# Attention tail and second half's output projection: scores of the last unit moved to other PSUM banks, projection split by contraction block, earlier statistics and expert-weight load

A Trainium2 kernel in raw Bass, reviewed for correctness before it was run.

## The reference

~~~python
import numpy as np
import jax
import jax.numpy as jnp
def _softmax(x, axis=-1):
    return jax.nn.softmax(x, axis=axis)
def _gelu(x):
    return jax.nn.gelu(x, approximate=True)
def _silu(x):
    return jax.nn.silu(x)
def _sigmoid(x):
    return jax.nn.sigmoid(x)
def _layernorm(x, axis=-1, eps=1e-05):
    m = jnp.mean(x, axis=axis, keepdims=True)
    v = jnp.var(x, axis=axis, keepdims=True)
    return (x - m) / jnp.sqrt(v + eps)
def _scatter_add(tgt, idx, src, axis=0):
    return tgt.at[idx].add(src)
def _segment_sum(src, seg, n):
    return jax.ops.segment_sum(src, seg, n)
kernel_name = 'mk_seq_preln_d1_jaxref_r8_412ad1'
def setup_inputs(seed: int=0):
    np.random.seed(seed)
    _w = jnp.asarray
    def _L0_attn_setup():
        import jax, jax.numpy as jnp
        import numpy as np
        HIDDEN = 256
        N_HEADS = 16
        HEAD_DIM = HIDDEN // N_HEADS
        def rotate_half(x):
            x1, x2 = jnp.split(x, 2, axis=-1)
            return jnp.concatenate([-x2, x1], axis=-1)
        key = jax.random.key(seed)
        k0, k1, k2, k3, k4 = jax.random.split(key, 5)
        B, S = (1, 256)
        scale = 1.0 / np.sqrt(HIDDEN)
        return {'hidden_states': jax.random.normal(k0, (B, S, HIDDEN), dtype=jnp.float32), 'Wq': jax.random.normal(k1, (HIDDEN, HIDDEN), dtype=jnp.float32) * scale, 'Wk': jax.random.normal(k2, (HIDDEN, HIDDEN), dtype=jnp.float32) * scale, 'Wv': jax.random.normal(k3, (HIDDEN, HIDDEN), dtype=jnp.float32) * scale, 'Wo': jax.random.normal(k4, (HIDDEN, HIDDEN), dtype=jnp.float32) * scale, 'gate': jnp.zeros((1, N_HEADS, 1, 1), dtype=jnp.float32)}
    _L0_attn_in = _L0_attn_setup()
    def _L0_ffn_setup():
        import jax, jax.numpy as jnp
        import numpy as np
        B, S, H, F, E, K = (2, 128, 256, 688, 8, 2)
        key = jax.random.key(seed)
        k0, k1, k2, k3, k4 = jax.random.split(key, 5)
        x = jax.random.normal(k0, (B, S, H), dtype=jnp.float32)
        router_w = jax.random.normal(k1, (E, H), dtype=jnp.float32) * 0.02
        gate_w = jax.random.normal(k2, (E, F, H), dtype=jnp.float32) * 0.02
        up_w = jax.random.normal(k3, (E, F, H), dtype=jnp.float32) * 0.02
        down_w = jax.random.normal(k4, (E, H, F), dtype=jnp.float32) * 0.02
        return {'x': x, 'router_w': router_w, 'gate_w': gate_w, 'up_w': up_w, 'down_w': down_w}
    _L0_ffn_in = _L0_ffn_setup()
    _d = {'L0_attn_hidden_states': _L0_attn_in['hidden_states'], 'L0_attn_Wq': _L0_attn_in['Wq'], 'L0_attn_Wk': _L0_attn_in['Wk'], 'L0_attn_Wv': _L0_attn_in['Wv'], 'L0_attn_Wo': _L0_attn_in['Wo'], 'L0_attn_gate': _L0_attn_in['gate'], 'L0_ffn_router_w': _L0_ffn_in['router_w'], 'L0_ffn_gate_w': _L0_ffn_in['gate_w'], 'L0_ffn_up_w': _L0_ffn_in['up_w'], 'L0_ffn_down_w': _L0_ffn_in['down_w']}
    _x0 = _d['L0_attn_hidden_states']
    _d['L0_attn_hidden_states'] = jax.random.normal(jax.random.fold_in(jax.random.key(seed), 1), (1, 1024, 256), dtype=_x0.dtype)
    del _x0
    return _d
def reference(L0_attn_hidden_states, L0_attn_Wq, L0_attn_Wk, L0_attn_Wv, L0_attn_Wo, L0_attn_gate, L0_ffn_router_w, L0_ffn_gate_w, L0_ffn_up_w, L0_ffn_down_w):
    def _L0_attn_ref(hidden_states, Wq, Wk, Wv, Wo, gate):
        import jax, jax.numpy as jnp
        import numpy as np
        HIDDEN = 256
        N_HEADS = 16
        HEAD_DIM = HIDDEN // N_HEADS
        def rotate_half(x):
            x1, x2 = jnp.split(x, 2, axis=-1)
            return jnp.concatenate([-x2, x1], axis=-1)
        B, S, H = hidden_states.shape
        q = hidden_states @ Wq.T
        k = hidden_states @ Wk.T
        v = hidden_states @ Wv.T
        inv_freq = 1.0 / 10000.0 ** (jnp.arange(0, H, 2, dtype=jnp.float32) / H)
        t = jnp.arange(S, dtype=jnp.float32)
        freqs = t[:, None] * inv_freq[None, :]
        emb = jnp.concatenate([freqs, freqs], axis=-1)[None]
        cos, sin = (jnp.cos(emb), jnp.sin(emb))
        q = q * cos + rotate_half(q) * sin
        k = k * cos + rotate_half(k) * sin
        def split_heads(x):
            return x.reshape(B, S, N_HEADS, HEAD_DIM).transpose(0, 2, 1, 3)
        q, k, v = (split_heads(q), split_heads(k), split_heads(v))
        k_feat = jax.nn.elu(k) + 1.0
        memory = jnp.einsum('bhsd,bhse->bhde', k_feat, v)
        norm_term = k_feat.sum(axis=2)
        q_feat = jax.nn.elu(q) + 1.0
        mem_out = jnp.einsum('bhsd,bhde->bhse', q_feat, memory)
        denom = jnp.einsum('bhsd,bhd->bhs', q_feat, norm_term)[..., None]
        mem_out = mem_out / denom
        scale = 1.0 / jnp.sqrt(jnp.float32(HEAD_DIM))
        scores = jnp.einsum('bhqd,bhkd->bhqk', q, k) * scale
        attn = jnp.einsum('bhqk,bhkd->bhqd', jax.nn.softmax(scores, axis=-1), v)
        g = jax.nn.sigmoid(gate)
        combined = g * mem_out + (1.0 - g) * attn
        combined = combined.transpose(0, 2, 1, 3).reshape(B, S, H)
        return combined @ Wo.T
    def _L0_ffn_ref(x, router_w, gate_w, up_w, down_w):
        import jax, jax.numpy as jnp
        import numpy as np
        B, S, H, F, E, K = (2, 128, 256, 688, 8, 2)
        b, s, h = x.shape
        xf = x.reshape(-1, h)
        logits = xf @ router_w.T
        top_v, top_i = jax.lax.top_k(logits, K)
        probs = jax.nn.softmax(top_v.astype(jnp.float32), axis=-1).astype(logits.dtype)
        combine = jnp.sum(jax.nn.one_hot(top_i, E, dtype=x.dtype) * probs[..., None], axis=1)
        g = jnp.einsum('th,efh->etf', xf, gate_w)
        u = jnp.einsum('th,efh->etf', xf, up_w)
        y = jnp.einsum('etf,ehf->eth', jax.nn.silu(g) * u, down_w)
        out = jnp.einsum('te,eth->th', combine, y)
        return out.reshape(b, s, h)
    x = L0_attn_hidden_states
    x = x + _L0_attn_ref(_layernorm(x, axis=-1), L0_attn_Wq, L0_attn_Wk, L0_attn_Wv, L0_attn_Wo, L0_attn_gate)
    x = x + _L0_ffn_ref(_layernorm(x, axis=-1), L0_ffn_router_w, L0_ffn_gate_w, L0_ffn_up_w, L0_ffn_down_w)
    return x
_drawn_inputs = setup_inputs
def setup_inputs(seed=0):
    import zlib
    import numpy as np
    out = dict(_drawn_inputs(seed))
    spreads = {'L0_attn_gate': (0.0, 0.8)}
    factors = {'L0_ffn_router_w': 3.276,
     'L0_ffn_gate_w': 2.879,
     'L0_ffn_up_w': 2.855,
     'L0_ffn_down_w': 2.86}
    for name, (base, spread) in spreads.items():
        noise = np.random.default_rng([zlib.crc32(name.encode()), seed]).standard_normal(out[name].shape)
        drawn = base * np.exp(spread * noise) if base else spread * noise
        out[name] = jnp.asarray(drawn.astype(out[name].dtype))
    for name, factor in factors.items():
        out[name] = (out[name] * factor).astype(out[name].dtype)
    return out
~~~

## The kernel before

This version passed the check below.

Parts that the change does not touch are left out, as marked.

~~~python
from contextlib import ExitStack
import concourse.bass as bass
from concourse import mybir
from concourse.alu_op_type import AluOpType as ALU
import numpy as np
ACT = mybir.ActivationFunctionType
F32, BF16, U32, I32 = mybir.dt.float32, mybir.dt.bfloat16, mybir.dt.uint32, mybir.dt.int32
AX = mybir.AxisListType
P = 128
T, H, NH = 1024, 256, 16
HD = H // NH
TT, HB = T // P, H // P
HALF = T // 2
E, F, K = 8, 688, 2
FB = [P, P, P, P, 88, 88]
FO = [sum(FB[:i]) for i in range(len(FB))]
FN = F // 2
NTILE = (K * T + E * (P - 1)) // P
PAIRS = (NTILE - 1) // 2
NSLOT = (E * T) + P
ROW = H + 2
EPS = 1e-5
NQ = NH // 4
UNITS = 2 * NQ
STEPS = 32
GROUPS = 6
QPART = [0, 0, 1, 1, 0, 2]
KPART = [0, 1, 0, 1, 2, 0]
SROWS = GROUPS * HD
LEAD = 44
PEEL = 11
C_ID, C_MASK, C_TRI, C_LTI, C_J, C_IOTA = 0, 128, 256, 384, 448, 512
C_EVEN = C_IOTA + E
C_ROW0 = C_EVEN + PAIRS
C_PAD = C_ROW0 + NTILE + 1
C_TOK = C_PAD + 1
C_LIST = C_TOK + TT
C_TAU = C_LIST + E
NCONST = C_TAU + (NTILE + 1) * E
def constants():
# ... lines 41 to 47 left out
    c[:, C_J:C_J + E * E] = np.tile(np.arange(T // P) * P, E)
# ... lines 49 to 58 left out
def block_kernel(nc, x_d, w_d, rope_d, const_d, gate_d, router_d, gu_d, dn_d, out_d):
    ctx = ExitStack()
    with ctx:
        WORDS = 53200
        mem = ctx.enter_context(nc.sbuf_tensor("mem", [P, WORDS], F32))
        psum = ctx.enter_context(nc.psum_tensor("psum", [P, 8, 512], F32))
# ... lines 65 to 74 left out
        G = 0
# ... lines 76 to 92 left out
        A = E * HB * 2 * F
# ... lines 94 to 176 left out
        parts_d = nc.dram_tensor("parts_d", [2, 3, H, T], BF16).ap()
        xg_d = nc.dram_tensor("xg_d", [NSLOT, ROW], F32).ap()
        sum_d = nc.dram_tensor("sum_d", [T + P, H], F32).ap()
        def sem(name):
            return ctx.enter_context(nc.semaphore(name))
# ... lines 182 to 206 left out
        combT_ps, combT_ready, wo_ps, x2_ready, xn2_ready, row_ready, xn2T_ps, xn2T_ready = (sem(n) for n in
            ("combT_ps", "combT_ready", "wo_ps", "x2_ready", "xn2_ready", "row_ready", "xn2T_ps", "xn2T_ready"))
        lg_ps, lg_read, top_ready, pexp_ready, chosen_ready, rank_ps, slot_ready, expert_ready = (sem(n) for n in
            ("lg_ps", "lg_read", "top_ready", "pexp_ready", "chosen_ready", "rank_ps", "slot_ready", "expert_ready"))
        sum_init, scattered = sem("sum_init"), sem("scattered")
        gu_in, dn_in = sem("gu_in"), sem("dn_in")
        xg_in = [sem("xg_in0"), sem("xg_in1")]
        xgT_ps, xgT_ready, gu_ps, silu_ready, hid_ready = (sem(n) for n in
# ... lines 215 to 218 left out
        QK_IDX = [(0, 0), (0, 1), (1, 0), (1, 1)]
# ... lines 220 to 224 left out
        ALL = STEPS * UNITS
        def attention(eng, steps):
            for t in range(PEEL):
                steps(0, t)
            with eng.Fori(0, NQ // 2) as i:
                for t in range(PEEL, 2 * STEPS + PEEL):
                    steps(i, t)
            for t in range(PEEL, NQ * STEPS):
                steps(NQ // 2, t)
        LW = P + 8
        LIN = [list(range(g, min(g + 3, HB * TT))) for g in range(0, HB * TT, 3)]
        LIN_BANK = [4, 5, 6, 7, 6, 7]
        def bank(hf, idx):
            return idx if hf else 7
        POST = {NQ * STEPS + n: w for n, w in {
            13: ("combT", 0), 14: ("copy", 0), 15: ("combT", 1), 16: ("copy", 1),
            18: ("wo", 0), 19: ("add", 0), 27: ("wo", 1), 28: ("add", 1), 31: ("norm", 0),
            STEPS + 12: ("xn2T", 2), STEPS + 13: ("copy", 2), STEPS + 14: ("xn2T", 3),
            STEPS + 15: ("copy", 3), STEPS + 17: ("logits", 0), STEPS + 18: ("choose", 0),
            STEPS + 20: ("top", 0), STEPS + 28: ("rank", 0), STEPS + 29: ("place", 0)}.items()}
        def place(i, t):
            return 2 * i + t // STEPS, t % STEPS, 2 * STEPS * i + t
        block = ctx.enter_context(nc.Block())
        @block.sync
        def _(sp):
            for i in range(4):
                sp.dma_start(x[:, 2 * i:2 * i + 2, :], x_v[:, 2 * i:2 * i + 2, :]).then_inc(x_in[i], 16)
                if i == 1:
                    sp.dma_start(const, const_d).then_inc(const_in, 16)
            sp.dma_start(wqkv[:, 1], w_d[:, 1]).then_inc(w_in[1], 16)
            sp.dma_start(wo, w_d[:, 3]).then_inc(wo_in, 16)
            sp.dma_start(router, router_d).then_inc(router_in, 16)
            def parts_out(i):
# ... lines 258 to 261 left out
            def k_stack(qd, done):
                for g in range(GROUPS):
                    src = parts_d[0, KPART[g]].rearrange("(q j r) t -> q r j t", j=4, r=HD)[qd]
                    sp.dma_start(kst[g * HD:(g + 1) * HD, qd], src).then_inc(done, 16)
            def q_stack(qd, hf, sl):
                for g in range(GROUPS):
                    src = parts_d[1, QPART[g]].rearrange("(q j r) t -> q r j t", j=4, r=HD)[qd]
                    sp.dma_start(qst[g * HD:(g + 1) * HD, sl], src[:, :, cols(hf)]).then_inc(q_in, 16)
            def max_rows(u, sl):
                sp.wait_ge(mT_ready, u + 1)
                for s in range(2):
                    dst = qst[SROWS + s:SROWS + s + 1, sl].rearrange("p j q -> p (j q)")
                    sp.dma_start(dst, mT[16 * s:16 * s + 16]).then_inc(mrow_in, 16)
            for i in range(3):
# ... lines 276 to 290 left out
            with sp.Fori(1, NQ + 1) as u:
                sp.wait_ge(exp_ready, STEPS * u)
                sp.wait_ge(q_in, 16 * GROUPS * (u + 3))
                q_stack(u - 1, 1, (u + 3) % 4)
# ... lines 295 to 301 left out
            sp.dma_start(sum_d[T:], x[:, 0]).then_inc(sum_init, 16)
            sp.wait_ge(scattered, 16 * K * TT)
            sp.wait_ge(expert_ready, 2)
            def load_xg(t, par):
# ... lines 306 to 321 left out
        def _(pool):
# ... lines 323 to 331 left out
            for i, (w, hf) in enumerate(QK_IDX):
                o, c = (kT, qT)[w], cols(hf)
                pool.wait_ge(rope_mul, i + 1)
                nc.gpsimd.tensor_tensor(o[:, 0, c], tmp[:, 0], tmp[:, 1], ALU.subtract)
                nc.gpsimd.tensor_tensor(o[:, 1, c], tmp[:, 2], tmp[:, 3], ALU.add).then_inc(rope_ready, 1)
            tv = tmp.rearrange("p (b h) c -> p b (h c)", b=HB)
            for i, dst in enumerate((kfeat, qfeat)):
                pool.wait_ge(relu_ready, i + 1)
                pool.wait_ge(nexp_ready, i + 1)
                if i == 1:
                    pool.wait_ge(v_ps, 4)
                nc.gpsimd.tensor_tensor(dst, relu, tv, ALU.add).then_inc(feat_ready, 1)
            def stage_v(u, sl, qd):
                c = qd % 2 * 4 * HD
# ... lines 346 to 350 left out
            pool.wait_ge(xg_set, 1)
            pool.wait_ge(lin_ps, len(LIN))
            for i in range(4):
                pool.wait_ge(part_out[i], 48)
            def fill(lo, hi):
                pool.dma_start(xg_d[lo:hi].rearrange("(n p) h -> p n h", p=P),
                               xn2[:, 0, 0:1].to_broadcast([P, (hi - lo) // P, ROW])).then_inc(xg_filled, 16)
            for e in range(E):
                for m in range(2):
                    pool.wait_ge(av_ps, 4 * (e - e % 2) + 2 * (e % 2) + m + 1)
                    if m == 0:
                        fill(e * T, (e + 1) * T)
                    elif e < E - 1:
                        pool.dma_start(gu[:, e], gu_d[:, e]).then_inc(gu_in, 16)
                    else:
                        fill(E * T, NSLOT)
                if e in (2, 4, 6):
                    u = e // 2 + 1
                    stage_v(u, u % 2, u % NQ)
            pool.wait_ge(av_ps, 8 * NQ)
            stage_v(NQ + 1, (NQ + 1) % 2, 1)
            def scatter(hf):
                pool.wait_ge(slot_ready, hf + 1)
# ... lines 374 to 378 left out
            reciprocal_root(slice(0, 4), 5)
            for u in (UNITS - 2, UNITS - 1):
                pool.wait_ge(av_ps, 8 * (u - 1))
                stage_v(u, u % 2, u % NQ)
            pool.wait_ge(xg_filled, 16 * (E + 1))
            scatter(0)
            pool.wait_ge(sct_ps, ALL)
            for c, (o, n) in enumerate(zip(FO, FB)):
                pool.dma_start(dn[0:n, c], dn_d[o:o + n]).then_inc(dn_in, 16)
            reciprocal_root(slice(4, 8), 6)
            scatter(1)
            pool.dma_start(gu[:, E - 1], gu_d[:, E - 1]).then_inc(gu_in, 16)
            pool.wait_ge(sum_init, 48)
            def add_y(t, par):
                pool.wait_ge(y_ready, t + 1)
                pool.sem_inc(y_taken, 1)
                pool.indirect_dma_start(
                    out=sum_d, out_offset=bass.IndirectOffsetOnAxis(ap=meta_y[:, par, 1:2], axis=0),
                    in_=yt[:, par], in_offset=None, compute_op=ALU.add).then_inc(y_added, 16)
                pool.wait_ge(y_added, 16 * t + 16)
            pool.wait_ge(expert_ready, 2)
# ... lines 400 to 406 left out
        def _(act):
# ... lines 408 to 411 left out
            act.wait_ge(gate_in, 16)
            nc.scalar.activation(gate_e, gate, ACT.Exp, scale=-1.0).then_inc(gexp_ready, 1)
            for hf in range(2):
                for b in range(HB):
                    act.wait_ge(xnT_ps, 2 * hf + b + 1)
                    nc.scalar.copy(xnT[:, b, cols(hf)], psum[:, 2 * hf + b]).then_inc(xnT_ready, 1)
            for i, (w, hf) in enumerate(QK_IDX):
                act.wait_ge(rope_ready, i + 1)
                nc.scalar.copy(parts[:, w, 0, :, cols(hf)], (kT, qT)[w][:, :, cols(hf)]).then_inc(hi_ready, 1)
                if i == 2:
                    act.wait_ge(v_ps, 2)
# ... lines 423 to 425 left out
                act.wait_ge(res_ready, i + 1)
                nc.scalar.copy(parts[:, w, 1, :, cols(hf)], resid[:, i % 2]).then_inc(mid_ready, 1)
                if i == 2:
                    act.wait_ge(v_ps, 4)
# ... lines 430 to 432 left out
            for i in range(2):
                act.wait_ge(rope_mul, 4) if i == 0 else act.wait_ge(feat_ready, 1)
                nc.scalar.activation(relu, (kT, qT)[i], ACT.Relu).then_inc(relu_ready, 1)
                act.wait_ge(neg_ready, i + 1)
                nc.scalar.activation(tmp, tmp, ACT.Exp).then_inc(nexp_ready, 1)
            for i in range(4):
                b, g = i // 2, i % 2
                act.wait_ge(kft_ps, i + 1)
                nc.scalar.copy(kfeat_tok[:, 4 * g:4 * g + 4, b * P:(b + 1) * P],
                               psum[:, 4 + i].rearrange("p (n c) -> p n c", n=4)).then_inc(kft_ready, 1)
            def turned_copy(hf, n):
                if n < 2:
                    act.wait_ge(combT_ps, 2 * hf + n + 1)
                    nc.scalar.copy(combT[:, n], psum[:, bank(hf, n)]).then_inc(combT_ready, 1)
                else:
                    act.wait_ge(xn2T_ps, 2 * hf + n - 1)
                    nc.scalar.copy(xn2T[:, n - 2], psum[:, bank(hf, n + 2)]).then_inc(xn2T_ready, 1)
            def second_exp(hf):
                act.wait_ge(top_ready, hf + 1)
                nc.scalar.activation(pw_e, pw_d, ACT.Exp).then_inc(pexp_ready, 1)
            def osb_copy(u, par):
                act.wait_ge(av_ps, 8 * u + 8)
                nc.scalar.copy(osb[:, par], psum[:, 6]).then_inc(osb_ready, 1)
            def steps(i, t):
                u, r, n = place(i, t)
                if t % 4 == 0 and t >= 8:
                    act.wait_ge(av_ps, 16 * i + t // 4 - 1)
                act.wait_ge(sct_ps, n + 1)
                nc.scalar.activation(prob[:, t % 8], psum[:, 4 + t % 2], ACT.Exp,
                                     scale=HD ** -0.5).then_inc(exp_ready, 1)
                if r == 3 and t > 3:
                    osb_copy(u - 1, (t // STEPS - 1) % 2)
                if isinstance(n, int) and n in POST:
                    f, k = POST[n]
                    if f == "copy":
                        turned_copy(0, k)
                    if f == "top":
                        second_exp(0)
            attention(act, steps)
            osb_copy(7, 1)
            turned_copy(1, 0)
            turned_copy(1, 1)
            turned_copy(1, 2)
            turned_copy(1, 3)
            second_exp(1)
            def silu(t, par):
                act.wait_ge(gu_ps, t + 1)
                nc.scalar.activation(act_g[:, par].rearrange("p (b c) -> p b c", b=2),
                                     psum[:, 0:2, 0:FN], ACT.Silu).then_inc(silu_ready, 1)
            def weigh(t, par):
# ... lines 483 to 496 left out
            weigh(2 * pairs, 0)
        @block.vector
        def _(dve):
            V = nc.vector
            chain = [0]
            def link(ins):
                chain[0] += 1
                ins.then_inc(dve_step, 1)
                dve.wait_ge(dve_step, chain[0])
            def moments(lo, hi):
                for n in range(lo, hi):
                    ins = V.bn_stats(stat[:, n], x[:, n])
                link(ins)
                for n in range(lo, hi):
                    ins = V.bn_aggr(mv[:, n], stat[:, n])
                link(ins)
                V.tensor_scalar(rstd[:, lo:hi], mv[:, lo:hi, 1], EPS, None, ALU.add).then_inc(var_ready, 1)
            def normalise(i):
                dve.wait_ge(rstd_ready, i + 1)
                for n in (2 * i, 2 * i + 1):
                    V.tensor_scalar(xn[:, n], x[:, n], mv[:, n, 0:1], rstd[:, n:n + 1],
                                    ALU.subtract, ALU.mult).then_inc(xn_ready, 1)
            two = float(np.array(0xBF80BF80, np.uint32).view(np.float32))
            V.memset(mem[SROWS:SROWS + 2, A:A + 2 * NQ * T], two).then_inc(kst_set, 1)
            for i in range(4):
                dve.wait_ge(x_in[i], 16)
                moments(2 * i, 2 * i + 2)
                if i:
                    normalise(i - 1)
            normalise(3)
            dve.wait_ge(const_in, 16)
            V.tensor_copy(ident_b, ident).then_inc(identb_ready, 1)
            V.tensor_copy(tri_b, const[:, C_TRI:C_TRI + P])
            V.memset(ones_b, 1.0)
            V.memset(xn2[:, 0, 0, 0:H + 1], 0.0)
            V.tensor_copy(xn2[:, 0, 0, H + 1:ROW].bitcast(U32), const[:, C_PAD:C_PAD + 1]).then_inc(xg_set, 1)
            dve.wait_ge(gexp_ready, 1)
            link(V.tensor_scalar(gate_1, gate_e, 1.0, None, ALU.add))
            link(V.reciprocal(gate, gate_1))
            for k in range(2):
                V.tensor_copy(gate_2[:, k], gate)
            link(V.tensor_tensor(omg, gate, gate_e, ALU.mult))
            dve.wait_ge(rope_in, 16)
            def split(i):
# ... lines 541 to 559 left out
            def score_side(i, t):
                u, s, _ = place(i, t)
                par, k, pair = t // STEPS % 2, s // 2, STEPS * i + t // 2
                if s % 2:
                    dve.wait_ge(sc_ps, pair + 1)
                    V.tensor_reduce(mx[:, par, k:k + 1], banks(2 * (k % 2), 2), AX.X, ALU.max).then_inc(max_ready, 1)
                if s == STEPS - 1:
                    dve.wait_ge(max_ready, pair + 1)
                    V.tensor_copy(mhl[:, 0], mx[:, par]).then_inc(mhl_ready, 1)
                    dve.wait_ge(mhl_ready, 2 * u + 1)
# ... lines 570 to 610 left out
            def mix(u, qd, hf):
                o = psum[:, 7].rearrange("p (b j c) -> p b j c", b=4, j=4)
                dve.wait_ge(oT_ps, u + 1)
                V.reciprocal(den_r, o[:, :, :, HD]).then_inc(oT_read, 1)
                dve.wait_ge(oT_read, 4 * u + 1)
                om = omg.rearrange("p (q j) -> p q j", q=NQ)[:, qd]
                V.tensor_tensor(den_g, den_r, om.unsqueeze(1).to_broadcast([P, 4, 4]), ALU.mult).then_inc(oT_read, 1)
                dve.wait_ge(oT_read, 4 * u + 2)
                dst = comb.rearrange("p n (q c) -> p q n c", q=NQ)[:, qd]
                V.tensor_tensor(dst.rearrange("p n (j c) -> p n j c", c=HD), o[:, :, :, 0:HD],
                                den_g.unsqueeze(3).to_broadcast([P, 4, 4, HD]), ALU.mult).then_inc(oT_read, 1)
                dve.wait_ge(oT_read, 4 * u + 3)
                src = lin[:, 4 * hf:4 * hf + 4].rearrange("p n (q c) -> p q n c", q=NQ)[:, qd]
                V.tensor_tensor(dst, dst, src, ALU.add).then_inc(oT_read, 1)
            def add_x(hf, n):
                dve.wait_ge(wo_ps, 2 * hf + n + 1)
                c = slice(4 * hf + 2 * n, 4 * hf + 2 * n + 2)
                V.tensor_tensor(x[:, c], x[:, c], psum[:, bank(hf, 2 + n)].rearrange("p (n c) -> p n c", n=2),
                                ALU.add).then_inc(x2_ready, 1)
                dve.wait_ge(x2_ready, 2 * hf + n + 1)
            def second_norm(hf):
                dve.wait_ge(rstd_ready, 5 + hf)
                if hf:
                    dve.wait_ge(scattered, 16 * K * 4)
                else:
                    dve.wait_ge(xg_filled, 16 * (E + 1))
                for n in range(4):
                    m = 4 * hf + n
                    for k in range(K):
                        V.tensor_scalar(xn2[:, n, k, 0:H], x[:, m], mv[:, m, 0:1], rstd[:, m:m + 1],
                                        ALU.subtract, ALU.mult).then_inc(xn2_ready, 1)
            def choose(hf):
                dve.wait_ge(lg_ps, hf + 1)
                V.tensor_copy(lg, psum[:, bank(hf, 6), 0:4 * E].rearrange("p (n e) -> p n e", e=E)).then_inc(lg_read, 1)
                dve.wait_ge(lg_read, hf + 1)
                for n in range(4):
                    ins = V.max(top[:, n], lg[:, n])
                link(ins)
                V.tensor_tensor(pw_d, top[:, :, 1], top[:, :, 0], ALU.subtract).then_inc(top_ready, 1)
                for n in range(4):
                    ins = V.max_index(topi[:, n], top[:, n], lg[:, n])
                link(ins)
                link(V.tensor_copy(topf, topi[:, :, 0:K]))
                iota = const[:, C_IOTA:C_IOTA + E].unsqueeze(1).to_broadcast([P, 4, E])
                for k in range(K):
                    ins = V.tensor_tensor(onehot[:, k], topf[:, :, k:k + 1].to_broadcast([P, 4, E]), iota, ALU.is_equal)
                link(ins)
                V.tensor_tensor(chosen[:, 4 * hf:4 * hf + 4], onehot[:, 0], onehot[:, 1], ALU.add).then_inc(chosen_ready, 1)
            def place_rows(hf):
                dve.wait_ge(pexp_ready, hf + 1)
                link(V.tensor_scalar(pw_s, pw_e, 1.0, None, ALU.add))
                link(V.reciprocal(xn2[:, :, 0, H], pw_s))
                V.tensor_tensor(xn2[:, :, 1, H], xn2[:, :, 0, H], pw_e, ALU.mult)
                for k in range(K):
                    V.tensor_copy(xn2[:, :, k, H + 1].bitcast(U32), const[:, C_TOK + 4 * hf:C_TOK + 4 * hf + 4])
                dve.wait_ge(rank_ps, hf + 1)
                link(V.tensor_tensor(pos, psum[:, bank(hf, 7), 0:4 * E].rearrange("p (n e) -> p n e", e=E),
                                     const[:, C_LIST:C_LIST + E].unsqueeze(1).to_broadcast([P, 4, E]), ALU.add))
                for k in range(K):
                    ins = V.tensor_tensor(sel[:, k], onehot[:, k], pos, ALU.mult)
                link(ins)
                link(V.tensor_reduce(slot_f, sel, AX.X, ALU.add))
                V.tensor_copy(slot[:, hf], slot_f).then_inc(slot_ready, 1)
            def steps(i, t):
                u, r, n = place(i, t)
                if t in (2, 4):
                    lin_scale(3 + t // 2)
                if not (isinstance(n, int) and n + LEAD >= ALL):
                    score_side(i, t + LEAD)
                elif n + LEAD == ALL + 5:
                    max_turned(UNITS - 1)
                if r == 10 and t > 10:
                    unit = u - 1
                    mix(unit, (u + 3) % NQ, 0 if not isinstance(n, int) or unit < NQ else 1)
                if isinstance(n, int) and n in POST:
                    f, k = POST[n]
                    if f == "add":
                        add_x(0, k)
                        if k == 1:
                            moments(0, 4)
                    if f == "norm":
                        second_norm(0)
                    if f == "choose":
                        choose(0)
                    if f == "place":
                        place_rows(0)
            attention(dve, steps)
            mix(UNITS - 1, NQ - 1, 1)
            add_x(1, 0)
            add_x(1, 1)
            moments(4, 8)
            second_norm(1)
            choose(1)
            place_rows(1)
            link(V.tensor_copy(cnt, psum[:, 5, 0:E]))
            link(V.tensor_tensor(cmp, cnt.unsqueeze(2).to_broadcast([P, E, E]),
                                 const[:, C_J:C_J + E * E].rearrange("p (e j) -> p e j", e=E), ALU.is_gt))
            link(V.tensor_reduce(tiles, cmp, AX.X, ALU.add))
            link(V.tensor_tensor(cmp, tiles.unsqueeze(1).to_broadcast([P, E, E]),
                                 const[:, C_LTI:C_LTI + E * E].rearrange("p (e j) -> p e j", e=E), ALU.mult))
            link(V.tensor_reduce(cum, cmp, AX.X, ALU.add))
            link(V.tensor_tensor(even, cum[:, E - 1:E].to_broadcast([P, PAIRS]), const[:, C_EVEN:C_EVEN + PAIRS], ALU.is_ge))
            link(V.tensor_reduce(pairs_f, even, AX.X, ALU.add))
            V.tensor_copy(pairs_i, pairs_f)
            link(V.tensor_tensor(tau, cum.unsqueeze(1).to_broadcast([P, NTILE + 1, E]),
                                 const[:, C_TAU:].rearrange("p (n e) -> p n e", e=E), ALU.is_le))
            V.tensor_reduce(ex_f, tau, AX.X, ALU.add)
            link(V.tensor_tensor(tau_n, tau, tiles.unsqueeze(1).to_broadcast([P, NTILE + 1, E]), ALU.mult))
            link(V.tensor_reduce(ex_n, tau_n, AX.X, ALU.add))
            V.tensor_scalar(ex_i, ex_f, float(E - 1), None, ALU.min).then_inc(expert_ready, 1)
            link(V.scalar_tensor_tensor(out=ex_r, in0=ex_n, scalar=-float(P), in1=const[:, C_ROW0:C_ROW0 + NTILE + 1],
                                        op0=ALU.mult, op1=ALU.add))
            link(V.scalar_tensor_tensor(out=ex_n, in0=ex_f, scalar=float(T), in1=ex_r, op0=ALU.mult, op1=ALU.add))
            V.tensor_scalar(row_i, ex_n, float(E * T), None, ALU.min).then_inc(expert_ready, 1)
            def xgT_copy(t, par):
# ... lines 726 to 757 left out
        def _(pe):
            def mm(*a, **k):
                return nc.tensor.matmul(*a, **k)
            pe.wait_ge(const_in, 16)
# ... lines 762 to 800 left out
            def lin_out(j):
# ... lines 802 to 808 left out
                for k, g in enumerate(LIN[j]):
                    n, b = g // HB, g % HB
                    ins = mm(psum[:, LIN_BANK[j], k * LW:(k + 1) * LW], qfeat[:, b, n * P:(n + 1) * P],
                             state[:, b], start=True, stop=True)
                ins.then_inc(lin_ps, 1)
            def score(i, t):
                u, s, _ = place(i, t)
                k, kh = s // 2, s % 2
                j, qb = k // 4, k % 4
                pair = STEPS * i + t // 2
                if s == 0:
                    pe.wait_ge(q_in, 16 * GROUPS * (u + 1))
                if kh == 0 and t >= 4:
                    pe.wait_ge(max_ready, pair - 1)
                ins = mm(psum[:, 2 * (k % 2) + kh], qst[0:SROWS, u % 4, j, qb * P:(qb + 1) * P],
                         kst[0:SROWS, u % NQ, j, cols(kh)], start=True, stop=True)
                if kh:
                    ins.then_inc(sc_ps, 1)
            def turn_max(u, first=False):
                pe.wait_ge(mhl_ready, 2 * u + 2)
                nc.tensor.transpose(psum[0:32, 7, 0:P // 2].bitcast(BF16),
                                    mhl.rearrange("p s k -> p (s k)"), ident_b).then_inc(mT_ps, 1)
            def score_t(i, t):
                u, r, n = place(i, t)
                kb, j = r // 4, r % 4
                if r == 0:
                    pe.wait_ge(mrow_in, 32 * (u + 1))
                if t >= 2:
                    pe.wait_ge(exp_ready, n - 1)
                mm(psum[:, 4 + t % 2], kst[0:SROWS + 2, u % NQ, j, kb * P:(kb + 1) * P],
                   qst[0:SROWS + 2, u % 4, j], start=True, stop=True).then_inc(sct_ps, 1)
            def product(i, g):
                u, kb = 2 * i + g // 8, g % 8
                pe.wait_ge(exp_ready, 2 * STEPS * i + 4 * g + 4)
                if kb == 0:
                    if g:
                        pe.wait_ge(osb_ready, u)
                    pe.wait_ge(v_staged, u + 1)
                for j in range(4):
                    ins = mm(psum[32 * j:32 * j + 32, 6], vst[:, g // 8 % 2, kb, j], prob[:, (4 * g + j) % 8],
                             start=(kb == 0), stop=(kb == 7), skip_group_check=True)
                ins.then_inc(av_ps, 1)
            def turn_o(u, par):
                pe.wait_ge(osb_ready, u + 1)
                pe.wait_ge(mT_ready, u + 2 if not isinstance(u, int) else min(u + 2, UNITS))
                if isinstance(u, int) and u == NQ:
                    pe.wait_ge(x2_ready, 2)
                if isinstance(u, int) and u == NQ + 1:
                    pe.wait_ge(slot_ready, 1)
                for b in range(4):
                    ins = nc.tensor.transpose(psum[:, 7, b * P:(b + 1) * P], osb[:, par, b * P:(b + 1) * P], ident)
                ins.then_inc(oT_ps, 1)
            def post(hf, f, k):
                if f == "combT":
                    pe.wait_ge(oT_read, 4 * (4 * hf + 4))
                    if k == 1 and not hf:
                        pe.wait_ge(combT_ready, 1)
                    for n in range(4):
                        ins = nc.tensor.transpose(psum[:, bank(hf, k), n * P:(n + 1) * P],
                                                  comb[:, n, k * P:(k + 1) * P], ident)
                    ins.then_inc(combT_ps, 1)
                if f == "wo":
                    pe.wait_ge(combT_ready, 2 * hf + 2)
                    pe.wait_ge(wo_in, 16)
                    if k and not hf:
                        pe.wait_ge(mT_ready, NQ + 2)
                    for n in range(2):
                        for b in range(HB):
                            ins = mm(psum[:, bank(hf, 2 + k), n * H:(n + 1) * H],
                                     combT[:, b, (2 * k + n) * P:(2 * k + n + 1) * P], wo[:, b],
                                     start=(b == 0), stop=(b == HB - 1))
                    ins.then_inc(wo_ps, 1)
                if f == "xn2T":
                    b = k - 2
                    pe.wait_ge(xn2_ready, 8 * (hf + 1))
                    if not hf:
                        pe.wait_ge(xn2T_ready, 1) if b else pe.wait_ge(oT_read, 4 * (NQ + 1))
                    for n in range(4):
                        ins = nc.tensor.transpose(psum[:, bank(hf, 4 + b), n * P:(n + 1) * P],
                                                  xn2[:, n, 0, b * P:(b + 1) * P], ident)
                    ins.then_inc(xn2T_ps, 1)
                if f == "logits":
                    pe.wait_ge(xn2T_ready, 2 * hf + 2)
                    pe.wait_ge(router_in, 16)
                    for n in range(4):
                        for b in range(HB):
                            ins = mm(psum[:, bank(hf, 6), n * E:(n + 1) * E], xn2T[:, b, n * P:(n + 1) * P],
                                     router[:, b], start=(b == 0), stop=(b == HB - 1))
                    ins.then_inc(lg_ps, 1)
                if f == "rank":
                    if not hf:
                        pe.wait_ge(mT_ready, NQ + 3)
                    pe.wait_ge(chosen_ready, hf + 1)
                    o = psum[:, bank(hf, 7), 0:4 * E]
                    c = chosen[:, 4 * hf:4 * hf + 4].rearrange("p n e -> p (n e)")
                    mm(o, tri_b, c, start=True, stop=False)
                    for n in range(4 * hf + 3):
                        m = max(n - 4 * hf + 1, 0)
                        ins = mm(o[:, m * E:].rearrange("p (n e) -> p n e", e=E), ones_b,
                                 chosen[:, n:n + 1].to_broadcast([P, 4 - m, E]), start=False,
                                 stop=(n == 4 * hf + 2))
                    if hf:
                        for n in range(TT):
                            ins = mm(psum[:, 5, 0:E], ones_b, chosen[:, n], start=(n == 0), stop=(n == TT - 1))
                    ins.then_inc(rank_ps, 1)
            pe.wait_ge(kst_set, 1)
            pe.wait_ge(identb_ready, 1)
            pe.wait_ge(v_ready, 4)
            pe.wait_ge(k0_in, 16 * GROUPS)
            for s in range(LEAD):
                score(0, s)
                if s in (20, 22, 24, 26):
                    lin_turn((s - 20) // 4, (s - 20) // 2 % 2)
# ... lines 922 to 930 left out
            def steps(i, t):
                u, r, n = place(i, t)
                score_t(i, t)
                if not (isinstance(n, int) and n + LEAD >= ALL):
                    score(i, t + LEAD)
                if t in (1, 3):
                    lin_out(4 + t // 2)
                if t == 4:
                    pe.wait_ge(lin_ready, 5)
                if t % 4 == 1 and t > 1:
                    product(i, t // 4 - 1)
                if r == 8 and t > 8:
                    turn_o(u - 1, (t // STEPS - 1) % 2)
                if (t + LEAD) % STEPS == 3:
                    m = 2 * i + (t + LEAD) // STEPS - 1
                    if not (isinstance(n, int) and n + LEAD > ALL + 3):
                        pe.wait_ge(oT_read, 4 * (m - 1))
                        pe.wait_ge(lin_ready, 6)
                        if isinstance(m, int) and m == NQ + 1:
                            pe.wait_ge(x2_ready, 1)
                        if isinstance(m, int) and m == NQ + 2:
                            pe.wait_ge(lg_read, 1)
                        turn_max(m)
                if isinstance(n, int) and n in POST:
                    post(0, *POST[n])
            attention(pe, steps)
            product(NQ // 2, NQ * STEPS // 4 - 1)
            pe.wait_ge(oT_read, 4 * (UNITS - 1))
            turn_o(UNITS - 1, 1)
            for f, k in (("combT", 0), ("combT", 1), ("wo", 0), ("wo", 1), ("xn2T", 2), ("xn2T", 3),
                         ("logits", 0), ("rank", 0)):
                post(1, f, k)
            def load_expert(t):
                return pe.value_load(ex_i[0:1, bass.ts(t, 1)], min_val=0, max_val=E - 1)
            def gate_up(t, par, e, first=False):
                pe.wait_ge(xgT_ready, t + 1)
                if not first:
                    pe.wait_ge(hid_ready, t)
                for c in range(4):
                    for b in range(HB):
                        ins = mm(psum[:, c, 0:FN], xgT[:, par, b], gu[:, e, b, c * FN:(c + 1) * FN],
                                 start=(b == 0), stop=(b == HB - 1))
                ins.then_inc(gu_ps, 1)
# ... lines 974 to 984 left out
            def down(t, par, e):
                pe.wait_ge(hidT_ready, t + 1)
                pe.wait_ge(y_ready, t)
                for c, n in enumerate(FB):
                    ins = mm(psum[:, 6, 0:H], hidT[0:n, par, c], dn[0:n, c, e], start=(c == 0),
                             stop=(c == len(FB) - 1))
                ins.then_inc(y_ps, 1)
# ... lines 992 to 995 left out
            turn_x(1, 1)
            pe.wait_ge(gu_in, 16 * E)
            gate_up(0, 0, load_expert(0), first=True)
            turn_hidden(0, 0)
            pe.wait_ge(dn_in, 16 * len(FB))
            with pe.Fori(0, PAIRS) as i:
                with pe.If_lt(pe.to_reg(i), pairs):
# ... lines 1003 to 1009 left out
def kernel(**inputs):
# ... lines 1011 to 1029 left out
    args = [nc.dram_tensor(n, a.shape, mybir.dt.from_np(a.dtype), kind="ExternalInput").ap()
            for n, a in arrays.items()]
    args.append(nc.dram_tensor("out", [1, T, H], F32, kind="ExternalOutput").ap())
# ... lines 1033 to 1035 left out
~~~

## The change

The change shortens the serial tail after attention. In the last unit the transposed scores move to PSUM banks 0 to 3, which the max pass no longer needs. That leaves banks 4 and 5 free to start the second half's output projection with the first 128 columns of `comb` while attention still runs, and the other block is added afterwards. LayerNorm statistics are taken as each projected pair of token tiles arrives, the second transpose waits only for the first copy of the normalised rows, and the last expert's gate/up weights load as soon as the logits are done.

~~~diff
--- before.py
+++ after.py
@@ -234,15 +234,20 @@
         LW = P + 8
         LIN = [list(range(g, min(g + 3, HB * TT))) for g in range(0, HB * TT, 3)]
         LIN_BANK = [4, 5, 6, 7, 6, 7]
         def bank(hf, idx):
-            return idx if hf else 7
+            return (4, 0, 5, 4, 1, 2, 3, 6)[idx] if hf else 7
+        LAST = STEPS * (UNITS - 1)
+        def score_bank(n, t):
+            return n % 4 if isinstance(n, int) and n >= LAST else 4 + t % 2
         POST = {NQ * STEPS + n: w for n, w in {
-            13: ("combT", 0), 14: ("copy", 0), 15: ("combT", 1), 16: ("copy", 1),
-            18: ("wo", 0), 19: ("add", 0), 27: ("wo", 1), 28: ("add", 1), 31: ("norm", 0),
-            STEPS + 12: ("xn2T", 2), STEPS + 13: ("copy", 2), STEPS + 14: ("xn2T", 3),
-            STEPS + 15: ("copy", 3), STEPS + 17: ("logits", 0), STEPS + 18: ("choose", 0),
-            STEPS + 20: ("top", 0), STEPS + 28: ("rank", 0), STEPS + 29: ("place", 0)}.items()}
+            13: (0, "combT", 0), 14: (0, "copy", 0), 15: (0, "combT", 1), 16: (0, "copy", 1),
+            18: (0, "wo", 0), 19: (0, "add", 0), 27: (0, "wo", 1), 28: (0, "add", 1), 31: (0, "norm", 0),
+            STEPS + 12: (0, "xn2T", 2), STEPS + 13: (0, "copy", 2), STEPS + 14: (0, "xn2T", 3),
+            STEPS + 15: (0, "copy", 3), STEPS + 17: (0, "logits", 0), STEPS + 18: (0, "choose", 0),
+            STEPS + 20: (0, "top", 0), STEPS + 28: (0, "rank", 0), STEPS + 29: (0, "place", 0),
+            3 * STEPS + 13: (1, "combT", 0), 3 * STEPS + 15: (1, "copy", 0),
+            3 * STEPS + 19: (1, "wo", 0), 3 * STEPS + 23: (1, "wo", 1)}.items()}
         def place(i, t):
             return 2 * i + t // STEPS, t % STEPS, 2 * STEPS * i + t
         block = ctx.enter_context(nc.Block())
         @block.sync
@@ -385,10 +390,11 @@
             pool.wait_ge(sct_ps, ALL)
             for c, (o, n) in enumerate(zip(FO, FB)):
                 pool.dma_start(dn[0:n, c], dn_d[o:o + n]).then_inc(dn_in, 16)
             reciprocal_root(slice(4, 8), 6)
+            pool.wait_ge(lg_ps, 2)
+            pool.dma_start(gu[:, E - 1], gu_d[:, E - 1]).then_inc(gu_in, 16)
             scatter(1)
-            pool.dma_start(gu[:, E - 1], gu_d[:, E - 1]).then_inc(gu_in, 16)
             pool.wait_ge(sum_init, 48)
             def add_y(t, par):
                 pool.wait_ge(y_ready, t + 1)
                 pool.sem_inc(y_taken, 1)
@@ -457,21 +463,20 @@
                 u, r, n = place(i, t)
                 if t % 4 == 0 and t >= 8:
                     act.wait_ge(av_ps, 16 * i + t // 4 - 1)
                 act.wait_ge(sct_ps, n + 1)
-                nc.scalar.activation(prob[:, t % 8], psum[:, 4 + t % 2], ACT.Exp,
+                nc.scalar.activation(prob[:, t % 8], psum[:, score_bank(n, t)], ACT.Exp,
                                      scale=HD ** -0.5).then_inc(exp_ready, 1)
                 if r == 3 and t > 3:
                     osb_copy(u - 1, (t // STEPS - 1) % 2)
                 if isinstance(n, int) and n in POST:
-                    f, k = POST[n]
+                    hf, f, k = POST[n]
                     if f == "copy":
-                        turned_copy(0, k)
+                        turned_copy(hf, k)
                     if f == "top":
                         second_exp(0)
             attention(act, steps)
             osb_copy(7, 1)
-            turned_copy(1, 0)
             turned_copy(1, 1)
             turned_copy(1, 2)
             turned_copy(1, 3)
             second_exp(1)
@@ -502,12 +507,9 @@
             def link(ins):
                 chain[0] += 1
                 ins.then_inc(dve_step, 1)
                 dve.wait_ge(dve_step, chain[0])
-            def moments(lo, hi):
-                for n in range(lo, hi):
-                    ins = V.bn_stats(stat[:, n], x[:, n])
-                link(ins)
+            def spreads(lo, hi):
                 for n in range(lo, hi):
                     ins = V.bn_aggr(mv[:, n], stat[:, n])
                 link(ins)
                 V.tensor_scalar(rstd[:, lo:hi], mv[:, lo:hi, 1], EPS, None, ALU.add).then_inc(var_ready, 1)
@@ -519,9 +521,12 @@
             two = float(np.array(0xBF80BF80, np.uint32).view(np.float32))
             V.memset(mem[SROWS:SROWS + 2, A:A + 2 * NQ * T], two).then_inc(kst_set, 1)
             for i in range(4):
                 dve.wait_ge(x_in[i], 16)
-                moments(2 * i, 2 * i + 2)
+                for n in (2 * i, 2 * i + 1):
+                    ins = V.bn_stats(stat[:, n], x[:, n])
+                link(ins)
+                spreads(2 * i, 2 * i + 2)
                 if i:
                     normalise(i - 1)
             normalise(3)
             dve.wait_ge(const_in, 16)
@@ -627,17 +632,21 @@
                 c = slice(4 * hf + 2 * n, 4 * hf + 2 * n + 2)
                 V.tensor_tensor(x[:, c], x[:, c], psum[:, bank(hf, 2 + n)].rearrange("p (n c) -> p n c", n=2),
                                 ALU.add).then_inc(x2_ready, 1)
                 dve.wait_ge(x2_ready, 2 * hf + n + 1)
+                for m in range(c.start, c.stop):
+                    ins = V.bn_stats(stat[:, m], x[:, m])
+                if n == 1:
+                    link(ins)
             def second_norm(hf):
                 dve.wait_ge(rstd_ready, 5 + hf)
                 if hf:
                     dve.wait_ge(scattered, 16 * K * 4)
                 else:
                     dve.wait_ge(xg_filled, 16 * (E + 1))
-                for n in range(4):
-                    m = 4 * hf + n
-                    for k in range(K):
+                for k in range(K):
+                    for n in range(4):
+                        m = 4 * hf + n
                         V.tensor_scalar(xn2[:, n, k, 0:H], x[:, m], mv[:, m, 0:1], rstd[:, m:m + 1],
                                         ALU.subtract, ALU.mult).then_inc(xn2_ready, 1)
             def choose(hf):
                 dve.wait_ge(lg_ps, hf + 1)
@@ -682,13 +691,13 @@
                 if r == 10 and t > 10:
                     unit = u - 1
                     mix(unit, (u + 3) % NQ, 0 if not isinstance(n, int) or unit < NQ else 1)
                 if isinstance(n, int) and n in POST:
-                    f, k = POST[n]
+                    _, f, k = POST[n]
                     if f == "add":
                         add_x(0, k)
                         if k == 1:
-                            moments(0, 4)
+                            spreads(0, 4)
                     if f == "norm":
                         second_norm(0)
                     if f == "choose":
                         choose(0)
@@ -697,13 +706,13 @@
             attention(dve, steps)
             mix(UNITS - 1, NQ - 1, 1)
             add_x(1, 0)
             add_x(1, 1)
-            moments(4, 8)
+            spreads(4, 8)
             second_norm(1)
             choose(1)
             place_rows(1)
-            link(V.tensor_copy(cnt, psum[:, 5, 0:E]))
+            link(V.tensor_copy(cnt, psum[:, 0, 0:E]))
             link(V.tensor_tensor(cmp, cnt.unsqueeze(2).to_broadcast([P, E, E]),
                                  const[:, C_J:C_J + E * E].rearrange("p (e j) -> p e j", e=E), ALU.is_gt))
             link(V.tensor_reduce(tiles, cmp, AX.X, ALU.add))
             link(V.tensor_tensor(cmp, tiles.unsqueeze(1).to_broadcast([P, E, E]),
@@ -832,11 +841,15 @@
                 u, r, n = place(i, t)
                 kb, j = r // 4, r % 4
                 if r == 0:
                     pe.wait_ge(mrow_in, 32 * (u + 1))
-                if t >= 2:
+                if isinstance(n, int) and n >= LAST + 4:
+                    pe.wait_ge(exp_ready, n - 3)
+                elif isinstance(n, int) and n >= LAST:
+                    pe.wait_ge(max_ready, STEPS // 2 * UNITS)
+                elif t >= 2:
                     pe.wait_ge(exp_ready, n - 1)
-                mm(psum[:, 4 + t % 2], kst[0:SROWS + 2, u % NQ, j, kb * P:(kb + 1) * P],
+                mm(psum[:, score_bank(n, t)], kst[0:SROWS + 2, u % NQ, j, kb * P:(kb + 1) * P],
                    qst[0:SROWS + 2, u % 4, j], start=True, stop=True).then_inc(sct_ps, 1)
             def product(i, g):
                 u, kb = 2 * i + g // 8, g % 8
                 pe.wait_ge(exp_ready, 2 * STEPS * i + 4 * g + 4)
@@ -857,31 +870,40 @@
                     pe.wait_ge(slot_ready, 1)
                 for b in range(4):
                     ins = nc.tensor.transpose(psum[:, 7, b * P:(b + 1) * P], osb[:, par, b * P:(b + 1) * P], ident)
                 ins.then_inc(oT_ps, 1)
+            def project(hf, k, blocks):
+                for n in range(2):
+                    for b in blocks:
+                        ins = mm(psum[:, bank(hf, 2 + k), n * H:(n + 1) * H],
+                                 combT[:, b, (2 * k + n) * P:(2 * k + n + 1) * P], wo[:, b],
+                                 start=(b == 0), stop=(b == HB - 1), skip_group_check=True)
+                return ins
             def post(hf, f, k):
                 if f == "combT":
-                    pe.wait_ge(oT_read, 4 * (4 * hf + 4))
-                    if k == 1 and not hf:
-                        pe.wait_ge(combT_ready, 1)
+                    if hf:
+                        pe.wait_ge(oT_read, 4 * (NQ + 2 * k + 2))
+                        pe.wait_ge(exp_ready, LAST)
+                    else:
+                        pe.wait_ge(oT_read, 4 * NQ)
+                        if k:
+                            pe.wait_ge(combT_ready, 1)
                     for n in range(4):
                         ins = nc.tensor.transpose(psum[:, bank(hf, k), n * P:(n + 1) * P],
                                                   comb[:, n, k * P:(k + 1) * P], ident)
                     ins.then_inc(combT_ps, 1)
                 if f == "wo":
-                    pe.wait_ge(combT_ready, 2 * hf + 2)
+                    blocks = range(HB) if not hf else (0,)
+                    pe.wait_ge(combT_ready, 2 * hf + len(blocks))
                     pe.wait_ge(wo_in, 16)
                     if k and not hf:
                         pe.wait_ge(mT_ready, NQ + 2)
-                    for n in range(2):
-                        for b in range(HB):
-                            ins = mm(psum[:, bank(hf, 2 + k), n * H:(n + 1) * H],
-                                     combT[:, b, (2 * k + n) * P:(2 * k + n + 1) * P], wo[:, b],
-                                     start=(b == 0), stop=(b == HB - 1))
-                    ins.then_inc(wo_ps, 1)
+                    ins = project(hf, k, blocks)
+                    if not hf:
+                        ins.then_inc(wo_ps, 1)
                 if f == "xn2T":
                     b = k - 2
-                    pe.wait_ge(xn2_ready, 8 * (hf + 1))
+                    pe.wait_ge(xn2_ready, 8 * hf + 4)
                     if not hf:
                         pe.wait_ge(xn2T_ready, 1) if b else pe.wait_ge(oT_read, 4 * (NQ + 1))
                     for n in range(4):
                         ins = nc.tensor.transpose(psum[:, bank(hf, 4 + b), n * P:(n + 1) * P],
@@ -908,9 +930,9 @@
                                  chosen[:, n:n + 1].to_broadcast([P, 4 - m, E]), start=False,
                                  stop=(n == 4 * hf + 2))
                     if hf:
                         for n in range(TT):
-                            ins = mm(psum[:, 5, 0:E], ones_b, chosen[:, n], start=(n == 0), stop=(n == TT - 1))
+                            ins = mm(psum[:, 0, 0:E], ones_b, chosen[:, n], start=(n == 0), stop=(n == TT - 1))
                     ins.then_inc(rank_ps, 1)
             pe.wait_ge(kst_set, 1)
             pe.wait_ge(identb_ready, 1)
             pe.wait_ge(v_ready, 4)
@@ -951,15 +973,18 @@
                         if isinstance(m, int) and m == NQ + 2:
                             pe.wait_ge(lg_read, 1)
                         turn_max(m)
                 if isinstance(n, int) and n in POST:
-                    post(0, *POST[n])
+                    post(*POST[n])
             attention(pe, steps)
             product(NQ // 2, NQ * STEPS // 4 - 1)
             pe.wait_ge(oT_read, 4 * (UNITS - 1))
             turn_o(UNITS - 1, 1)
-            for f, k in (("combT", 0), ("combT", 1), ("wo", 0), ("wo", 1), ("xn2T", 2), ("xn2T", 3),
-                         ("logits", 0), ("rank", 0)):
+            post(1, "combT", 1)
+            pe.wait_ge(combT_ready, 4)
+            for k in range(2):
+                project(1, k, (1,)).then_inc(wo_ps, 1)
+            for f, k in (("xn2T", 2), ("xn2T", 3), ("logits", 0), ("rank", 0)):
                 post(1, f, k)
             def load_expert(t):
                 return pe.value_load(ex_i[0:1, bass.ts(t, 1)], min_val=0, max_val=E - 1)
             def gate_up(t, par, e, first=False):
~~~

## The check

The check is the build for the chip, then a run in the instruction-level simulator with its race detector on. The run must end, and the outputs must be finite and agree with the reference within bounds. The ways it can end:

A. it passes
B. a data race: two accesses to the same memory (SBUF, PSUM or DRAM) that nothing orders, a PSUM bank conflict among them
C. a semaphore race: a wait that different increments can meet, or an increment or clear that is not ordered with a wait and can change what the wait sees
D. deadlock or hang: instructions wait on each other for ever, whether the build finds the cycle, the simulator stops, or the run times out
E. NaN or inf turns up in an output or on the way
F. wrong values: finite, but they differ from the reference by more than the check allows
G. a read of memory that was never written or still holds another tile's data, or an access out of bounds
H. the build refuses the kernel: no space, an operand or instruction that the hardware rules do not allow, or a check of the builder such as low-precision accumulation
I. the chip stops the program with an error

## The review, before the run

**Last unit's score banks.** `LAST` is 224.
- Steps 224 to 227 write banks 0 to 3 after `pe.wait_ge(max_ready, STEPS // 2 * UNITS)`. That is 128, the total of 16 reduces over 8 units, so every max read is finished. The last max step is issued at t=83 and this wait comes at t=96, so there is no cycle.
- From 228 on, `exp_ready >= n - 3` covers the exp of step n-4, the previous user of the bank. ACT reads the same `score_bank(n, t)`. Safe.

**Banks 4 and 5.** Their last readers are exps 222 and 223, and `pe.wait_ge(exp_ready, LAST)` covers both. combT(1,0) goes to bank 4 at t=109. ACT copies it at t=111. wo(1,1) reuses bank 4 at t=119, after `combT_ready >= 3`. Safe.

**comb.** Block 0 needs units 4 and 5, and `oT_read >= 24` is six mixes. Block 1 needs 32. mix(6) writes columns 128 to 191 only. Safe.

**Tail banks.** `product(2, 31)` waits for `exp_ready >= 256`, so banks 0 to 3 are free for combT(1,1), xn2T and logits. Bank 6 (rank) follows `osb_ready >= 8` in `turn_o(7)`. `cnt` in bank 0 follows `combT_ready >= 4` and is read after `rank_ps >= 2`. Safe.

**Counts.** `wo_ps` gets 1 and 2 from half 0, then 3 and 4 only from the final `project` calls, which matches `2 * hf + n + 1`. `xn2_ready >= 8 * hf + 4` is exact because k=0 now comes first, and the transpose reads only k=0. `var_ready` still gets six increments.

**Statistics.** `bn_stats` follows the `x2_ready` wait. The link on the last one precedes `bn_aggr`, with the same in-order reliance as before.

**gu load.** It now follows `lg_ps >= 2` instead of `slot_ready >= 2`. Large buffers whose last reader is the logits matmul are safe. A small routing buffer under `gu[:, E - 1]` would race; the layout is not shown. Some doubt remains, but there is no cycle.

**Least trusted: `project` with a split contraction.** For half 1, `post` calls it with `blocks == (0,)`, and the tail calls it with `(1,)`. Tiles n=0 and n=1 share one 2 KiB bank, columns 0:256 and 256:512, on all partitions. Both use `start=(b == 0)`. The order in bank 5 is:
1. n=0, b=0, start: bits are cleared over the bank, then set on columns 0:256.
2. n=1, b=0, start: bits are cleared over the whole bank again, columns 0:256 included, then set on 256:512.
3. Tail, n=0, b=1, no start: the bits of 0:256 are clear, so it overwrites.
4. Tail, n=1, b=1, no start: the bits are set, so it accumulates correctly.

The Trainium skill's PSUM page states this rule: a start clears the written bits of the whole bank in the quadrants written, so two open groups there cannot both start. The old loop closed n=0 before starting n=1. The new `skip_group_check=True` silences the check that guards against this. In `product` that flag is legitimate, because the four groups lie in different quadrants. Here they share all four.

Bank 4 (k=1) behaves the same. Token tiles 4 and 6 (`4 * hf + 2 * k + n` with n=0) therefore lose the block-0 half of the attention projection, which is heads 0 to 7. The data stay finite and every access is ordered, so neither the race detector nor a NaN would speak.

**Size of the error.** Softmax over 1024 keys gives attention outputs of a few hundredths, so 256 rows shift by roughly 0.03. Router logits move by a similar amount. Some of those rows should change their top-2 experts, and their FFN output then changes by tenths. That should exceed the bounds.

Chances: A 6%, B 6%, C 1%, D 2%, E 1%, F 81%, G 1%, H 2%, I 0%.

Forecast: F

## The result

The version gave wrong values.

~~~text
output 0 (1, 1024, 256): relative error 3.709e-02 (under 2e-2 is asked for); farthest at (0, 528, 158): -0.8205761313438416 for 0.9892537593841553
~~~

## The repair

A later version passed the same check. Against the failing version:

~~~diff
--- before.py
+++ after.py
@@ -870,19 +870,19 @@
                     pe.wait_ge(slot_ready, 1)
                 for b in range(4):
                     ins = nc.tensor.transpose(psum[:, 7, b * P:(b + 1) * P], osb[:, par, b * P:(b + 1) * P], ident)
                 ins.then_inc(oT_ps, 1)
             def project(hf, k, blocks):
                 for n in range(2):
                     for b in blocks:
                         ins = mm(psum[:, bank(hf, 2 + k), n * H:(n + 1) * H],
                                  combT[:, b, (2 * k + n) * P:(2 * k + n + 1) * P], wo[:, b],
-                                 start=(b == 0), stop=(b == HB - 1), skip_group_check=True)
+                                 start=(n == b == 0), stop=(b == HB - 1), skip_group_check=True)
                 return ins
             def post(hf, f, k):
                 if f == "combT":
                     if hf:
                         pe.wait_ge(oT_read, 4 * (NQ + 2 * k + 2))
                         pe.wait_ge(exp_ready, LAST)
                     else:
                         pe.wait_ge(oT_read, 4 * NQ)
                         if k:
~~~

## Why

**The fault.** It lies in the start flag of the new helper `project`, together with the way half 1 calls it. The helper issues each product with `start=(b == 0), stop=(b == HB - 1), skip_group_check=True`, whatever the value of `n`. The two values of `n` write `psum[:, bank(hf, 2 + k), n * H:(n + 1) * H]`. These are columns 0:256 and 256:512 of one 2 KiB bank, on all 128 partitions.

For half 1, `post` sets `blocks` to `(0,)`, so only the b=0 products run there. The b=1 products come after attention, in `project(1, k, (1,)).then_inc(wo_ps, 1)`. Both column groups of a bank are therefore open between the two calls.

The Trainium skill's PSUM page says that a matmul with the start flag clears the written bits, not the data, of the whole bank in the quadrants it writes. A matmul without the flag adds where the bit is set and overwrites where it is clear. For bank 5 (k=0) this gives:

1. n=0, b=0, start: the bits of the bank are cleared, then set on 0:256.
2. n=1, b=0, start: the bits of the whole bank are cleared again, then set on 256:512. The sums in 0:256 stay, with their bits clear.
3. n=0, b=1, no start: the bits of 0:256 are clear, so the block-1 product replaces the block-0 product.
4. n=1, b=1, no start: the bits are set, so the sum is right.

Bank 4 (k=1) goes the same way.

**From there to the message.** `add_x(1, n)` adds these banks to `x[:, c]`. The n=0 column groups belong to token tiles 4 and 6. Those tiles lack the share of `comb` columns 0:128, which is heads 0 to 7. The damaged rows then pass through the norm, the router and the experts. The reported farthest element is row 528, and 528 = 4 · 128 + 16, so it lies in tile 4 if each tile holds 128 consecutive rows (the line that defines `x_v` is left out). The values are finite and every access is ordered, so the run ended normally with a relative error of 3.709e-02 against a bound of 2e-2.

**Why the earlier kernel was right.** It ran b=0 and b=1 for n=0 before the start for n=1. The second start cleared the bits of a group that was already finished, and nothing accumulated there afterwards. Half 0 keeps that order in the failing version.

**The repair.** It changes one expression, to `start=(n == b == 0)`. Only the first product in a bank now clears bits. The n=1, b=0 product finds its columns clear and overwrites, which sets them. Both b=1 products then find set bits and add. The call with `(1,)` never starts. Half 0 also works: n=1, b=0 overwrites, and b=1 adds.

This cures the arithmetic. It does not hide anything: `skip_group_check=True` is the same in both versions. The other parts of the failing change also stand unchanged in the version that passed. These include the score banks, the earlier `gu` load, the split statistics and the reordered normalised copies. With the start flag mended, none of them makes the check fail.

**Not settled.** Only one position is printed, so the evidence does not show that rows outside tiles 4 and 6 are correct. It also does not show how much of the difference of about 1.8 at row 528 comes from changed expert choices and how much from the shifted projection passing through the same experts.

## On a chip

The fault would do the same harm on trn2: the partial sums of two token tiles would be overwritten, with no error raised. This rests on the Trainium skill's PSUM page, which gives the bank-and-quadrant clearing as measured on silicon and says that two open groups in one bank and quadrant cannot both use the start flag.

## The review in hindsight

The review named the cause and the right letter. The deciding step was its four-line trace of bank 5, whose third line says "the bits of 0:256 are clear, so it overwrites". It followed the written bits across the two calls of `project` and so did not treat each call as correct in itself. From that it named tiles 4 and 6, and the reported row 528 fits tile 4.

One remark was weaker than it sounded. "The new `skip_group_check=True` silences the check that guards against this" was stated without any message or code showing what that check covers. The flag stays in the version that passed, so its presence was not the fault. The doubt about the earlier `gu` load is closed, as far as this check can show, by the run of the later version, which keeps that load where it is.

## What to carry to other kernels

When an accumulation is split so that part runs early and the rest later, list every column group open in the same PSUM bank and quadrants in the meantime. The groups cannot each carry a start flag. The way used here puts it on the first matmul issued in the bank alone, and the other groups' first products find clear bits and overwrite; check that this first matmul writes every quadrant the groups use and that the groups keep to disjoint columns. A loop order that finishes each group before starting the next can hide a flag per group that becomes wrong once the groups interleave. No ordering check will report it, so trace the written bits by hand.
